# A change to a kernel

A Trainium2 kernel in raw Bass. Each change is traced through the code before it is run; then its result is given, and at the end why.

## The inputs

From the reference program:

~~~python
kernel_name = 'mk_flamingo_gated_d2_seqx_r2_d0c4ad'
~~~

The reference program's inputs, by name, type and shape:

~~~text
x: float32 [4, 1024, 1024]
ctx_2048: float32 [4, 1024, 1024]
g_xattn: float32 [2]
g_ffn: float32 [2]
L0_ffn_weight: float32 [1024, 1024]
L0_ffn_norm_weight: float32 [1024]
L1_ffn_router_w: float32 [1024, 8]
L1_ffn_Wa: float32 [8, 1024, 128]
L1_ffn_Wb: float32 [8, 128, 1024]
~~~

## The kernel

This version passes the check below. Parts that the changes do not touch are left out, as marked.

~~~python
from contextlib import ExitStack
import concourse.bass as bass
from concourse import mybir
P = 128
B, S, D = 4, 1024, 1024
TILES = B * S // P
PER_BATCH = S // P
KB = D // P
HALF = 512
E, RANK = 8, 128
HEAD_ROWS = 128
FP8_MAX, ACT_EPS, W_EPS = 448.0, 1e-4, 1e-6
# ... lines 13 to 16 left out
W_AMP = 2.0 ** 15
PROB_AMP = 1024.0
# ... lines 19 to 24 stand in the diff
TINY = 1e-17
F32, F16, BF16 = mybir.dt.float32, mybir.dt.float16, mybir.dt.bfloat16
U32, U16 = mybir.dt.uint32, mybir.dt.uint16
ALU = mybir.AluOpType
# ... lines 29 to 48 stand in the diff
    def at(self, tile, k=None, shift=0):
        return tile * self.per + (self.per * shift + (self.per if k is None else k))
def flamingo_two_layers(nc, x, ctx_in, g_xattn, g_ffn, w0, gamma, router_w, wa, wb, out):
# ... lines 52 to 59 left out
    with ExitStack() as stack:
        def sb(name, shape, dt=F32):
            return stack.enter_context(nc.sbuf_tensor(name, shape, dt))
        def signal(name, per=1):
            return Signal(stack.enter_context(nc.semaphore(name)), per)
# ... lines 65 to 74 stand in the diff
        gate_in, gate = sb("gate_in", [P, 4]), sb("gate", [P, 4])
        neg_half, neg_one = sb("neg_half", [P, TILES]), sb("neg_one", [P, 1])
        half_pow = sb("half_pow", [P, TILES])
        head_tab = sb("head_tab", [P, TILES, 3])
        row_tab = sb("row_tab", [P, TILES, 2])
# ... lines 80 to 84 left out
        def small(n=1):
            used[0] += n
            return tiny[:, used[0] - n:used[0]]
        def quarters(ap):
            return ap.rearrange("p (a n) -> p a n", n=D)
# ... lines 90 to 98 stand in the diff
        WST = [slot[11], slot[12]]
        RAW = [slot[11][:], slot[12][:], slot[3][:]]
        ident = slot[13][:, 0:P]
        rw_raw = slot[13][:, P:P + KB * E].rearrange("p (k e) -> p k e", k=KB)
        ones = slot[13][:, 256:256 + P]
# ... lines 104 to 110 stand in the diff
        def raw(kind, r):
# ... lines 112 to 122 stand in the diff
        cjunk = slot[13][:, HALF + 2 * BK:HALF + 3 * BK]
# ... lines 124 to 130 stand in the diff
        wsum, wmax = small(), small()
        wsc, winv, wam, winvs, wamp, wab, ocol, rcol = (
            small(), small(), small(3), small(3), small(3), small(),
            small(), small())
# ... lines 135 to 144 left out
        PT = probs[:].rearrange("p (h k m) -> p h k m", h=2, k=2 * KB)
        def halves(ap):
            return ap[:, 0:D], ap[:, D:2 * D]
        KHL, VHL = [halves(k) for k in K2], [halves(v) for v in V2]
# ... lines 149 to 156 left out
        lg0, lg1, lgt, top8, placef, lone, lmask, lexp, lpick, comb, experts = (small(E) for i in range(11))
        place = sb("place", [P, E], U32)
        lneg, lsum, linv = small(), small(), small()
        sc = stack.enter_context(nc.psum_tensor("sc", [P, 2, D], F32))
# ... lines 161 to 170 stand in the diff
        def spread(ap, n=P):
            return ap.unsqueeze(2).to_broadcast([P, ap.shape[1], n])
        const_in, ids, gates, rw_in = signal("const_in", 16), signal("ids"), signal("gates"), signal("rw_in", 16)
# ... lines 174 to 182 stand in the diff
                                         signal("x_q"))
        x_d, x_hi, x_lo, x_turned = signal("x_d", 3), signal("x_hi"), signal("x_lo"), signals("x_turned", 2, 32)
        mm1, e_x1, x1_out, e_st, e_sq, e_max = (signal("mm1"), signal("e_x1"), signal("x1_out", 16), signal("e_st"),
                                                signal("e_sq"), signal("e_max"))
        st_in, st_red = signals("st_in", 2, 16), signal("st_red")
        wf_dve, wf_pe, wf_pool = signal("wf_dve"), signal("wf_pe"), signal("wf_pool")
# ... lines 189 to 218 left out
        def after(eng, sig, tile, k=None):
            if tile >= 0:
                eng.wait_ge(sig.sem, sig.at(tile, k))
# ... lines 222 to 231 stand in the diff
            b, i = divmod(m, PER_BATCH)
            ring = c_in[m % C_RING]
            eng.dma_start(C[m % C_RING][:, r * P:(r + 1) * P], c_sets[b, i * CHUNK + r]).then_inc(ring.sem, 16)
# ... lines 235 to 242 stand in the diff
            for g, (first, count) in enumerate(C_GROUPS):
                if first <= m < first + count:
                    eng.wait_ge(c0_in[g].sem, c0_in[g].at(0))
# ... lines 246 to 251 left out
        def _(sp):
            def load_c(m):
                count = C_PAIRS.get(m, 1)
# ... lines 255 to 257 left out
                if count == 2:
                    for k in range(KB):
                        load_c_columns(sp, m, count, k, c_in[m % C_RING])
                else:
                    for r in range(CHUNK):
                        load_c_rows(sp, m, r)
# ... lines 264 to 270 stand in the diff
            sp.dma_start(gamma_b[:], gamma.partition_broadcast(P)).then_inc(const_in.sem, 16)
            sp.dma_start(rw_raw, router_w.rearrange("(k p) e -> p k e", p=P)).then_inc(rw_in.sem, 16)
# ... lines 273 to 400 left out
        def _(pool):
            pool.memset(ident, 0.0).then_inc(ids.sem, 1)
            pool.memset(neg_half[:], -0.5)
            pool.memset(ones, 1.0).then_inc(ids.sem, 1)
# ... lines 405 to 413 stand in the diff
            def x_rstd(n):
                i = n % 2
                pool.wait_ge(x_st.sem, x_st.at(n))
                after(pool, x_rs, n - 1)
                pool.tensor_scalar(xa_[:], xmv[:, i, 1:2], LN_EPS, 1.0, ALU.add, ALU.mult).then_inc(x_ra.sem, 1)
                pool.wait_ge(x_ra.sem, x_ra.at(n))
                pool.tensor_tensor(xrstd[:, i:i + 1], xa_[:], neg_half[:, 0:1], ALU.pow).then_inc(x_rs.sem, 1)
            def x_low(n):
                pool.wait_ge(x_q.sem, x_q.at(n))
                pool.wait_ge(x_d.sem, x_d.at(n))
                if n >= 2:
                    pool.wait_ge(x_turned[n % 2].sem, x_turned[n % 2].at(n // 2 - 1))
                pool.tensor_tensor(blocks(XHL[n % 2][1]), blocks(XQ[n % 2]), spread(xdl[:, n % 4]), ALU.mult)\
                    .then_inc(x_lo.sem, 1)
            def x_round(n):
# ... lines 429 to 439 stand in the diff
                pool.tensor_scalar(head_tab[:, heads, 0], crh[:], AMP, 1.0, ALU.mult, ALU.mult).then_inc(cf_tab.sem, 1)
                pool.tensor_scalar(head_tab[:, heads, 1], cham[:], HEAD_ROWS ** -0.5 / (AMP * AMP), 1.0, ALU.mult,
                                   ALU.mult).then_inc(cf_tab.sem, 1)
                pool.tensor_scalar(head_tab[:, heads, 2], cham[:], gate[:, 1:2], 1.0 / (AMP * PROB_AMP), ALU.mult,
# ... lines 444 to 446 left out
            def weight_roots():
                pool.wait_ge(wf_dve.sem, 4)
                pool.tensor_tensor(wfin[:, 1:3], wfin[:, 1:3], half_pow[:, 0:2], ALU.pow).then_inc(wf_root.sem, 1)
# ... lines 450 to 458 left out
            def weight_factors():
                pool.wait_ge(wf_dve.sem, 10)
                pool.tensor_scalar(wamp[:], winvs[:], AMP, 1.0, ALU.mult, ALU.mult).then_inc(wf_pool.sem, 1)
                pool.tensor_tensor(wab[:], wam[:, 0:1], wam[:, 1:2], ALU.mult).then_inc(wf_pool.sem, 1)
                pool.tensor_scalar(rcol[:], wam[:, 2:3], 1.0 / (AMP * AMP), 1.0, ALU.mult, ALU.mult).then_inc(wf_pool.sem, 1)
                pool.tensor_scalar(wgate[:], wsc[:], gate[:, 2:3], 1.0 / QP, ALU.mult, ALU.mult).then_inc(wf_pool.sem, 1)
                pool.wait_ge(wf_pool.sem, 2)
                pool.tensor_scalar(ocol[:], wab[:], gate[:, 3:4], 1.0 / (AMP ** 3 * HID_SHRINK), ALU.mult,
                                   ALU.mult).then_inc(wf_pool.sem, 1)
            for n in range(X_EARLY):
                x_rstd(n)
# ... lines 470 to 492 stand in the diff
            pool.wait_ge(go.sem, 1)
            def ln_factors(n, st, p, mv, a, rs, nb):
                pool.wait_ge(st.sem, st.at(n))
                pool.tensor_scalar(a[:], mv[:, 1:2], LN_EPS, 1.0 / (AMP * AMP), ALU.add, ALU.mult).then_inc(p.sem, 1)
# ... lines 497 to 503 left out
            def hidden_low(n, h):
                half = slice(h * HALF, (h + 1) * HALF)
# ... lines 506 to 521 left out
            for n in range(-1, TILES + 1):
# ... lines 523 to 546 left out
                    hidden_low(n - 1, 1)
                if cur:
# ... lines 549 to 557 stand in the diff
                                       scale=factors[:, k:k + 1])
                a.then_inc(sig.sem, 1)
            def centre(n):
# ... lines 561 to 563 left out
                after(act, x_q, n - 3)
                act.activation(XC[n % 3][:], XP[n % X_RING], ACT.Identity, bias=xmv[:, i, 0:1], scale=-1.0)\
# ... lines 566 to 596 stand in the diff
                if r >= KB // 2:
                    act.wait_ge(w_lo_set.sem, w_lo_set.at(KB // 2 - 1))
                act.activation(raw(0, r), raw(0, r), ACT.Identity, scale=winv[:]).then_inc(w_n.sem, 1)
                act.activation(wa_hi[:, r, :], raw(1, r), ACT.Identity, scale=wamp[:, 0:1]).then_inc(w_hi_set.sem, 1)
                act.activation(wb_hi[:, r, :], raw(2, r), ACT.Identity, scale=wamp[:, 1:2]).then_inc(w_hi_set.sem, 1)
            def weight_stat(t):
                act.wait_ge(st_in[t % 2].sem, st_in[t % 2].at(t // 2))
                act.activation(WST[t % 2][:], WST[t % 2][:], ACT.Abs if t < KB else ACT.Square,
                               accum_out=wst[:, t:t + 1]).then_inc(st_red.sem, 1)
            for n in range(X_EARLY):
                centre(n)
            for n in range(X_EARLY):
# ... lines 609 to 636 stand in the diff
            def key_high(n):
                act.wait_ge(kx_in.sem, kx_in.at(n))
                act.activation(KHL[n % 2][0], KX[:], ACT.Identity, scale=head_tab[:, n, 0:1]).then_inc(k_hi.sem, 1)
# ... lines 640 to 673 left out
            def hidden_high(n, h):
                half = slice(h * HALF, (h + 1) * HALF)
# ... lines 676 to 720 left out
        def _(pe):
# ... lines 722 to 740 stand in the diff
                w = j // PER_BATCH % 2
                hi, lo = XT[j % 2]
                for k in ks:
                    cols = slice(k * P, (k + 1) * P)
                    for lhs, rhs, start, stop in ((hi, w_hi[w], k == 0, False), (hi, w_lo[w], False, False),
                                                  (lo, w_hi[w], False, k == KB - 1)):
                        for h in range(2):
                            mm = pe.matmul(sc[:, j % 2, h * HALF:(h + 1) * HALF], lhs[:, cols],
                                           rhs[:, k, h * HALF:(h + 1) * HALF], start=start, stop=stop)
# ... lines 750 to 778 stand in the diff
            pe.transpose(g_spread, wide[0:1, :], ident[0:1, 0:1]).then_inc(g_pe.sem, 1)
            pe.wait_ge(go.sem, 1)
            def three_pass_half(a, h, l_hi, l_lo, r_hi, r_lo, ks=range(KB)):
                cols = slice(h * HALF, (h + 1) * HALF)
                for k in ks:
# ... lines 784 to 786 left out
                    mm = pe.matmul(accs[:, a, :], lhs_lo, r_hi[:, k, cols], start=False, stop=k == KB - 1)
                return mm
            def scores(n, c):
# ... lines 790 to 799 left out
                for i, j, start, stop in ((0, 0, True, False), (0, 1, False, False), (1, 0, False, True)):
                    for h in range(2):
                        mm = pe.matmul(sc[:, c % 2, h * HALF:(h + 1) * HALF], q[i][:, c * P:(c + 1) * P],
                                       k[j][:, h * HALF:(h + 1) * HALF], start=start, stop=stop)
                mm.then_inc(s_sc.sem, 1)
            def values(n, h, ks):
# ... lines 806 to 814 left out
                for j in ks:
# ... lines 816 to 818 left out
                    mm = pe.matmul(accs[:, ACC_V, :], v[1][:, cols], PT[:, h, j, :], start=False, stop=j == KB - 1)
                if ks[-1] == KB - 1:
                    mm.then_inc(s_pv.sem, 1)
            def ternary(n):
# ... lines 823 to 825 left out
                for h in range(2):
                    for k in range(KB):
                        mm = pe.matmul(accs[:, ACC_TERN + h, :], Q2T[:, k * P:(k + 1) * P],
# ... lines 829 to 839 left out
            def hidden(n, h, ks):
# ... lines 841 to 845 left out
                mm = three_pass_half((ACC_H0, ACC_H1)[h], h, MTHL[0], MTHL[1], wa_hi, wa_lo, ks)
                if ks[-1] == KB - 1:
                    mm.then_inc(h_mm.sem, 1)
            def output(n, h, ks):
# ... lines 850 to 855 left out
                mm = three_pass_half((ACC_O0, ACC_O1)[h], h, HTHL[0], HTHL[1], wb_hi, wb_lo, ks)
# ... lines 857 to 894 left out
        def _(dve):
            def half_stats(src, h, st, sig):
                dve.bn_stats(st[:, 6 * h:6 * h + 6], src[:, h * HALF:(h + 1) * HALF]).then_inc(sig.sem, 1)
            def row_stats(src, st, mv, sig, n):
                for h in range(2):
# ... lines 900 to 922 stand in the diff
                after(dve, x_st, n - 1)
                row_stats(XP[n % X_RING], xst, xmv[:, i], x_st, n)
            def x_max(n):
# ... lines 926 to 946 stand in the diff
                dve.scalar_tensor_tensor(out=hi, in0=d, scalar=SPLIT7, in1=xt2[:], op0=ALU.mult,
                                         op1=ALU.subtract).then_inc(x_d.sem, 1)
                dve.wait_ge(x_d.sem, x_d.at(n, 2))
                dve.tensor_tensor(lo, d, hi, ALU.subtract).then_inc(x_d.sem, 1)
# ... lines 951 to 955 left out
            def c_widest(b):
                dve.wait_ge(ca_max.sem, ca_max.at(PER_BATCH * (b + 1) - 1))
                dve.tensor_reduce(cmx[:], cam[:, b % 2, :], AX.X, ALU.max).then_inc(cf_wide.sem, 1)
                dve.wait_ge(ids.sem, 4)
                dve.wait_ge(cf_wide.sem, cf_wide.at(b, 1))
                dve.tensor_scalar(wide, ones, cmx[:], None, ALU.mult).then_inc(cf_wide.sem, 1)
            def c_factors(b):
# ... lines 963 to 970 left out
                dve.tensor_tensor_reduce(out=cjunk, in0=csafe, in1=own_block, scale=1.0, scalar=0.0, op0=ALU.mult,
                                         op1=ALU.max, accum_out=cown[:]).then_inc(cf_d.sem, 1)
                dve.wait_ge(cf_d.sem, cf_d.at(b, 3))
# ... lines 974 to 979 stand in the diff
                dve.reciprocal(crh[:], cham[:]).then_inc(cf_d.sem, 1)
                dve.reciprocal(crb[:], cbm[:]).then_inc(cf_d.sem, 1)
                dve.wait_ge(cf_d.sem, cf_d.at(b, 8))
# ... lines 983 to 987 left out
                dve.scalar_tensor_tensor(out=cdh[:], in0=cdq[:], scalar=SPLIT7, in1=ct2[:], op0=ALU.mult,
                                         op1=ALU.subtract).then_inc(cf_d.sem, 1)
                dve.wait_ge(cf_d.sem, cf_d.at(b, 11))
                dve.tensor_tensor(cdl[:], cdq[:], cdh[:], ALU.subtract).then_inc(cf_d.sem, 1)
# ... lines 992 to 1000 stand in the diff
                dve.wait_ge(mm1.sem, mm1.at(n))
                if n % PER_BATCH == 0:
                    dve.wait_ge(cf_tab.sem, cf_tab.at(b))
                dve.scalar_tensor_tensor(out=XP[n % X_RING], in0=sc[:, n % 2, :], scalar=ecol[:, b:b + 1], in1=XP[n % X_RING],
                                         op0=ALU.mult, op1=ALU.add, accum_out=esum[:, i:i + 1]).then_inc(e_x1.sem, 1)
                dve.wait_ge(e_x1.sem, e_x1.at(n))
# ... lines 1007 to 1013 stand in the diff
                dve.wait_ge(rw_in.sem, 16)
                dve.tensor_reduce(wfin[:, 0:1], wst[:, 0:KB], AX.X, ALU.add).then_inc(wf_dve.sem, 1)
                dve.tensor_reduce(wfin[:, 1:2], wst[:, KB:2 * KB], AX.X, ALU.max).then_inc(wf_dve.sem, 1)
                dve.tensor_reduce(wfin[:, 2:3], wst[:, 2 * KB:3 * KB], AX.X, ALU.max).then_inc(wf_dve.sem, 1)
                dve.tensor_reduce(wfin[:, 3:4], rw_raw, AX.XY, ALU.max, apply_absolute_value=True)\
                   .then_inc(wf_dve.sem, 1)
# ... lines 1020 to 1026 stand in the diff
                dve.tensor_scalar(wide[0:1, :], ones[0:1, :], wsum[0:1, :], None, ALU.mult).then_inc(wf_dve.sem, 1)
            def weight_factors():
                dve.wait_ge(wf_pe.sem, 2)
                dve.tensor_scalar(wsc[:], w_spread[:, 0:1], 1.0 / (D * D), SCALE_EPS, ALU.mult, ALU.max)
                dve.tensor_scalar(wam[:], w_spread[:, 1:4], TINY, None, ALU.max).then_inc(wf_dve.sem, 1)
                dve.wait_ge(wf_dve.sem, 9)
                dve.reciprocal(winv[:], wsc[:])
                dve.reciprocal(winvs[:], wam[:]).then_inc(wf_dve.sem, 1)
            def router_split():
                dve.wait_ge(wf_pool.sem, 5)
                dve.tensor_scalar(rw_hl[:, :, 0:E], rw_raw, wamp[:, 2:3], None, ALU.mult).then_inc(wf_dve.sem, 1)
                dve.wait_ge(wf_dve.sem, 11)
                dve.scalar_tensor_tensor(out=rw_hl[:, :, E:2 * E], in0=rw_raw, scalar=wamp[:, 2:3],
                                         in1=rw_hl[:, :, 0:E], op0=ALU.mult, op1=ALU.subtract).then_inc(wf_dve.sem, 1)
            def ternary_round(r):
                dve.wait_ge(w_n.sem, w_n.at(r))
                w = raw(0, r)
                dve.tensor_scalar(w, w, 1.0, -1.0, ALU.min, ALU.max).then_inc(w_clip.sem, 1)
                dve.wait_ge(w_clip.sem, w_clip.at(r))
                after(dve, w_turned, r - 1)
                dve.tensor_scalar(W0T, w, ROUND_INT, ROUND_INT, ALU.add, ALU.subtract).then_inc(w_tern.sem, 1)
            def weight_low(r):
                dve.wait_ge(w_hi_set.sem, w_hi_set.at(r))
                for kind, t, hi, col in ((1, wa_lo, wa_hi, 0), (2, wb_lo, wb_hi, 1)):
                    dve.scalar_tensor_tensor(out=t[:, r, :], in0=raw(kind, r), scalar=wamp[:, col:col + 1], in1=hi[:, r, :],
                                             op0=ALU.mult, op1=ALU.subtract).then_inc(w_lo_set.sem, 1)
# ... lines 1053 to 1057 left out
            for n in range(X_EARLY):
                x_max(n)
# ... lines 1060 to 1104 stand in the diff
            dve.wait_ge(g_pe.sem, 1)
            dve.tensor_reduce(gone[0:1, :], g_turn, AX.X, ALU.max).then_inc(g_dve.sem, 1)
# ... lines 1107 to 1140 left out
            def key_low(n):
                dve.wait_ge(k_hi.sem, k_hi.at(n))
                hi, lo = KHL[n % 2]
# ... lines 1144 to 1279 left out
~~~

## The check

Each version is built for the chip and then run in the instruction-level simulator with its race detector on. The run must end, and the outputs must be finite and agree with the reference within bounds. A version can fail by a data race, a semaphore race, a deadlock, NaN or inf, wrong values, a read of memory that it has not written, or a refusal by the build. The simulator fills memory that was never written with NaN and refuses most reads of bytes that still belong to an earlier tile.

## Change 1, to the kernel above

~~~diff
--- before.py
+++ after.py
@@ -19,6 +19,7 @@
 HID_SHRINK = 2.0 ** -12
 ROUND_INT = 1.5 * 2.0 ** 23
 ROUND_FP8 = 1.5 * 2.0 ** 20
+STEP_FP8 = 2.0 ** 20
 FP8_MIN_NORMAL = 2.0 ** -6
 EXP_MASK = 0x7F80
 SPLIT7 = 2.0 ** 17 + 1.0
@@ -29,20 +30,19 @@
 ACT = mybir.ActivationFunctionType
 AX = mybir.AxisListType
 ds = bass.ds
-FIRST, LAST = -11, TILES + 1
-C_SCALE, C_ROUND, C_FILL, C_EVICT, C_MAX = 11, 10, 9, 8, 19
+FIRST, LAST = -10, TILES + 1
+C_ABS, C_ROUND, C_FILL, C_MAX = 10, 9, 8, 19
 PREP = 24
-X_RING, C_RING = 7, 11
+X_RING, C_RING = 7, 12
 GROUPS, GROUP_ROWS, CHUNK = 16, 64, 8
-TABLE_STEPS = tuple(PER_BATCH * b - 11 for b in range(1, B))
-C_BEFORE_TURN = {b: PER_BATCH * b - 11 + C_EVICT if b else -1 for b in range(B)}
-W_TURN_AFTER = PREP - 3 + C_EVICT
+HALF_CHUNK = CHUNK // 2
+TABLE_STEPS = tuple(PER_BATCH * b - C_ABS for b in range(1, B))
+C_GROUPS = ((0, 4), (4, 4), (8, 3), (11, 1))
+C_PAIRS = {12: 2, 13: 0, 14: 2, 15: 0}
 STAT_STEPS = 21
-C_GROUPS = ((0, 4), (4, 4), (8, 3))
-C_PAIRS = {11: 2, 12: 0, 13: 2, 14: 0}
 X_EARLY, NORM_COLS = 2, 4
 PREP_TILES = (25, 26, 27)
-FILL_HI, FILL_LO = 2.0 ** 6, 2.0 ** 14
+FILL = 2.0 ** 8
 class Signal:
     def __init__(self, sem, per):
         self.sem, self.per = sem, per
@@ -65,10 +65,11 @@
         def signals(name, n, per=1):
             return [signal(f"{name}{i}", per) for i in range(n)]
         tern = sb("tern", [P, KB, D], F16)
-        wa_hi, wa_lo = sb("wa_hi", [P, KB, D], F16), sb("wa_lo", [P, KB, D], F16)
+        wa_both = sb("wa_both", [P, 2, KB, D], F16)
+        wa_hi, wa_lo = wa_both[:, 0], wa_both[:, 1]
         wb_hi, wb_lo = sb("wb_hi", [P, E, D], F16), sb("wb_lo", [P, E, D], F16)
         probs = sb("probs", [P, 2 * KB * D], F16)
-        arena = [probs[:, 0:KB * D], probs[:, KB * D:]] + [sb(f"arena{i}", [P, KB * D], F16) for i in range(2, 4)]
+        arena = [None, None] + [sb(f"arena{i}", [P, KB * D], F16) for i in range(2, 4)]
         slot = [sb(f"slot{i}", [P, D]) for i in range(14)]
         gamma_b = sb("gamma_b", [P, D])
         rw_hl = sb("rw_hl", [P, KB, 2 * E], F16)
@@ -90,9 +91,9 @@
         a2, a3 = quarters(arena[2][:].bitcast(F32)), quarters(arena[3][:].bitcast(F32))
         XP = [a2[:, i] for i in range(4)] + [a3[:, i] for i in range(3)]
         XS = a3[:, 3]
-        XSTEP, CSTEP = XS.bitcast(BF16)[:, 0:D], slot[3][:].bitcast(BF16)[:, 0:D]
+        XSTEP, CSTEP = [[t.bitcast(BF16)[:, i * D:(i + 1) * D] for i in range(2)] for t in (XS, slot[3][:])]
         XC = [slot[i] for i in range(3)]
-        SQ, GSQ = slot[4], slot[10]
+        GSQ = slot[10]
         XQ = lo_hi(slot[5])
         XHL = [lo_hi(slot[6]), lo_hi(slot[7])]
         XT = [lo_hi(slot[8]), lo_hi(slot[9])]
@@ -104,7 +105,7 @@
         wide = slot[13][:, 384:HALF]
         W0T = slot[13][:, HALF:D].bitcast(F16)
         rings = [quarters(t[:].rearrange("p e n -> p (e n)").bitcast(F32)) for t in (tern, wb_hi, wb_lo)]
-        C = [ring[:, i] for ring in rings for i in range(4)][:C_RING]
+        C = [ring[:, i] for ring in rings for i in range(4)][:C_RING - 1] + [slot[4][:]]
         CQ = lo_hi(rings[2][:, 3])
         RAW_EARLY = [rings[1][:, 2], rings[1][:, 3], rings[2][:, 2]]
         RAW_LATE = [XP[tile % X_RING] for tile in PREP_TILES]
@@ -112,11 +113,12 @@
             if r % 2 == 0:
                 return RAW[kind]
             return (RAW_EARLY if r < KB // 2 else RAW_LATE)[kind]
-        w_hi = [wa_hi[:], arena[0][:].rearrange("p (k n) -> p k n", k=KB)]
-        w_lo = [wa_lo[:], arena[1][:].rearrange("p (k n) -> p k n", k=KB)]
+        w_both = [wa_both[:], probs[:].rearrange("p (t k n) -> p t k n", t=2, k=KB)]
+        w_hi, w_lo = [w[:, 0] for w in w_both], [w[:, 1] for w in w_both]
         xst, xmv, xa_, xrstd = small(12), sb("xmv", [P, 2, 2]), small(), small(2)
-        xam, xsafe, xrec, xk = small(KB), sb("xsafe", [P, 2, KB]), small(KB), sb("xk", [P, 2, KB])
-        xt2, eps8, top8x = small(KB), small(KB), small(KB)
+        apart = [small(2 * KB).rearrange("p (k two) -> p k two", two=2)[:, :, 0] for i in range(6)]
+        xam, xrec, xsafe, xk = apart[0], apart[1], apart[2:4], apart[4:6]
+        xt2 = small(KB)
         xdh, xdl = (slot[13][:, 192 + i * 32:224 + i * 32].rearrange("p (a k) -> p a k", a=4) for i in range(2))
         BK = PER_BATCH * KB
         own_block, csafe = slot[13][:, HALF:HALF + BK], slot[13][:, HALF + BK:HALF + 2 * BK]
@@ -124,7 +126,7 @@
         cam = slot[13][:, HALF + 3 * BK:HALF + 3 * BK + 2 * PER_BATCH].rearrange("p (b i) -> p b i", b=2)
         diag = slot[13][:, D - 2 * P:D].bitcast(F16).rearrange("p (b n) -> p b n", b=2)
         cham, crh, cbm, crb = small(PER_BATCH), small(PER_BATCH), small(), small()
-        cmx, cown, crec, crk = small(), small(), small(), small(2)
+        cmx, cown, crec, crk, cstep = small(), small(), small(), small(2), small(2)
         cdq, ct2, cdh, cdl = small(), small(), small(), small()
         ecol = small(B)
         wst, wfin = small(3 * KB), small(4)
@@ -161,10 +163,10 @@
         accs = stack.enter_context(nc.psum_tensor("accs", [P, 4, HALF], F32))
         ACC_TERN, ACC_O1, ACC_R, ACC_O0, ACC_H1, ACC_V, ACC_H0 = 0, 0, 1, 2, 2, 3, 3
         c_spread = accs[:, 0, 0:P]
-        fills = accs[:].rearrange("p a n -> p (a n)")
-        filled = fills.rearrange("p (r t k s) -> p t k s r", r=CHUNK, t=2, k=KB)
-        w_out = [[w[b].rearrange("p k (s r) -> p k s r", s=GROUPS) for b in range(2)] for w in (w_hi, w_lo)]
-        w_turn, w_spread = accs[0:4, 2, 0:P], accs[:, 3, 0:4]
+        fills, SQ = (accs[:, i:i + 2, :].rearrange("p a n -> p (a n)") for i in (0, 2))
+        filled = fills.rearrange("p (r t n) -> p t n r", r=HALF_CHUNK, t=2)
+        w_out = [w.rearrange("p t k (s r) -> p t (k s) r", s=GROUPS) for w in w_both]
+        w_turn, w_spread = accs[0:4, 0, 0:P], accs[:, 1, 0:4]
         g_turn, g_spread = accs[0:1, 0, 0:P], accs[:, 1, 0:1]
         def blocks(ap):
             return ap.rearrange("p (k n) -> p k n", k=ap.shape[1] // P)
@@ -174,9 +176,9 @@
         gsq, blocked = signal("gsq"), signal("blocked")
         c0_in, c_in = signals("c0_in", len(C_GROUPS), 16 * KB), signals("c_in", C_RING, 16 * CHUNK)
         ca_max, cf_wide, cf_spread = signal("ca_max"), signal("cf_wide", 2), signal("cf_spread")
-        cf_d, cf_k, cf_diag, cf_tab = signal("cf_d", 12), signal("cf_k"), signal("cf_diag", 2), signal("cf_tab", 4)
-        c_v, c_u, c_q, c_fill, c_hi, c_lo = (signal(f"c_{n}") for n in ("v", "u", "q", "fill", "hi", "lo"))
-        c_s = signal("c_s", 2)
+        cf_d, cf_k, cf_diag, cf_tab = signal("cf_d", 12), signal("cf_k", 2), signal("cf_diag", 2), signal("cf_tab", 4)
+        c_a, c_s, c_u, c_q = (signal(f"c_{n}") for n in ("a", "s", "u", "q"))
+        c_fill, c_out = signal("c_fill", 2), signal("c_out", 2)
         x_in, x_st, x_ra, x_rs, x_xc = (signals("x_in", 2, 16), signal("x_st", 3), signal("x_ra"), signal("x_rs"),
                                         signal("x_xc"))
         x_am, x_k, x_v, x_s, x_u, x_q = (signal("x_am", 3), signal("x_k"), signal("x_v"), signal("x_s", 2), signal("x_u"),
@@ -222,10 +224,9 @@
         def is_x(n):
             return 0 <= n < TILES
         def maxima_of(j):
-            return [m for m in range(PER_BATCH, TILES)
-                    if j == (min(m - C_MAX + 1, -4) if m < 2 * PER_BATCH else m - C_MAX)]
+            return [m for m in range(PER_BATCH, TILES) if j == (m - C_MAX + 1 if m < 2 * PER_BATCH else m - C_MAX)]
         def stats_of(j):
-            return [t for t in range(3 * KB) if t * STAT_STEPS // (3 * KB) == j]
+            return [t for t in range(3 * KB) if j == (t - KB if t < KB else (t - KB) * STAT_STEPS // (2 * KB))]
         def is_c(m, start=0):
             return start <= m < TILES
         def load_c_rows(eng, m, r):
@@ -235,8 +236,11 @@
         def load_c_columns(eng, m, count, k, sig):
             b, i = divmod(m, PER_BATCH)
             at = m % C_RING
-            ring = (tern, wb_hi, wb_lo)[at // 4][:].rearrange("p e n -> p (e n)").bitcast(F32)
-            dst = ring[k::KB, (at % 4) * D:(at % 4 + count) * D].rearrange("p (r q) -> p r q", q=P)
+            if at == C_RING - 1:
+                ring, first = slot[4][:], 0
+            else:
+                ring, first = (tern, wb_hi, wb_lo)[at // 4][:].rearrange("p e n -> p (e n)").bitcast(F32), at % 4
+            dst = ring[k::KB, first * D:(first + count) * D].rearrange("p (r q) -> p r q", q=P)
             src = c_columns[b, k][:, i * CHUNK:(i + count) * CHUNK]
             eng.dma_start(dst, src).then_inc(sig.sem, 16)
         def c_loaded(eng, m):
@@ -264,7 +268,7 @@
             for n in range(X_EARLY):
                 sp.dma_start(XP[n], rows(x_rows, n)).then_inc(x_in[n].sem, 16)
             for g, (first, count) in enumerate(C_GROUPS):
-                for k in range(KB // 2):
+                for k in range(KB):
                     load_c_columns(sp, first, count, k, c0_in[g])
             sp.dma_start(gate_in[:, 0:2], g_xattn.partition_broadcast(P)).then_inc(const_in.sem, 16)
             sp.dma_start(gate_in[:, 2:4], g_ffn.partition_broadcast(P)).then_inc(const_in.sem, 16)
@@ -405,9 +409,7 @@
             for e in range(E):
                 pool.memset(experts[:, e:e + 1], float(e))
             pool.memset(neg_one[:], -1.0)
-            pool.memset(half_pow[:], 0.5)
-            pool.memset(eps8, ACT_EPS)
-            pool.memset(top8x, FP8_MAX).then_inc(ids.sem, 1)
+            pool.memset(half_pow[:], 0.5).then_inc(ids.sem, 1)
             pool.wait_ge(ids.sem, 3)
             pool.affine_select(out=ident, in_=ident, compare_op=ALU.not_equal, fill=1.0, base=0,
                                pattern=[[-1, P]], channel_multiplier=1).then_inc(ids.sem, 1)
@@ -429,11 +431,11 @@
                 pool.wait_ge(x_u.sem, x_u.at(n))
                 after(pool, x_hi, n - 2)
                 after(pool, x_lo, n - 2)
-                pool.tensor_tensor(XQ[n % 2], XC[n % 3][:], XSTEP, ALU.subtract).then_inc(x_q.sem, 1)
+                pool.tensor_tensor(XQ[n % 2], XC[n % 3][:], XSTEP[n % 2], ALU.subtract).then_inc(x_q.sem, 1)
             def c_round(m):
                 pool.wait_ge(c_u.sem, c_u.at(m))
                 after(pool, c_fill, m - 2)
-                pool.tensor_tensor(CQ[m % 2], C[m % C_RING], CSTEP, ALU.subtract).then_inc(c_q.sem, 1)
+                pool.tensor_tensor(CQ[m % 2], C[m % C_RING], CSTEP[m % 2], ALU.subtract).then_inc(c_q.sem, 1)
             def c_tables(b):
                 heads = slice(b * PER_BATCH, (b + 1) * PER_BATCH)
                 pool.wait_ge(cf_d.sem, cf_d.at(b, 8))
@@ -470,23 +472,24 @@
             for n in range(X_EARLY):
                 x_round(n)
                 x_low(n)
-            pool.wait_ge(gates.sem, 1)
-            c_tables(0)
             for j in range(FIRST, LAST + 1):
-                if is_x(j + 1) and j + 1 >= X_EARLY:
-                    x_low(j + 1)
-                if is_x(j + 4) and j + 4 >= X_EARLY:
-                    x_rstd(j + 4)
-                if j in TABLE_STEPS:
-                    c_tables((j + 11) // PER_BATCH)
-                if j == PREP - 1:
-                    weight_factors()
-                if j == PREP - 3:
-                    weight_roots()
                 if is_x(j + 2) and j + 2 >= X_EARLY:
                     x_round(j + 2)
                 if is_c(j + C_ROUND):
                     c_round(j + C_ROUND)
+                if is_x(j + 2) and j + 2 >= X_EARLY:
+                    x_low(j + 2)
+                if is_x(j + 4) and j + 4 >= X_EARLY:
+                    x_rstd(j + 4)
+                if j == -4:
+                    pool.wait_ge(gates.sem, 1)
+                    c_tables(0)
+                if j in TABLE_STEPS:
+                    c_tables((j + C_ABS) // PER_BATCH)
+                if j == PREP - 1:
+                    weight_factors()
+                if j == PREP - 4:
+                    weight_roots()
                 if PREP <= j < PREP + TILES // NORM_COLS - 1:
                     row_norms((j - PREP) * NORM_COLS, NORM_COLS)
             row_norms(TILES - NORM_COLS, NORM_COLS)
@@ -549,9 +552,6 @@
                     row_factor(n, 7)
         @block.scalar
         def _(act):
-            for g, (first, count) in enumerate(C_GROUPS):
-                for k in range(KB // 2, KB):
-                    load_c_columns(act, first, count, k, c0_in[g])
             def by_block(dst, src, factors, sig):
                 for k in range(KB):
                     a = act.activation(dst[:, k * P:(k + 1) * P], src[:, k * P:(k + 1) * P], ACT.Identity,
@@ -566,31 +566,31 @@
                    .then_inc(x_xc.sem, 1)
             def x_scale(n):
                 act.wait_ge(x_k.sem, x_k.at(n))
-                by_block(XC[n % 3], XC[n % 3], xk[:, n % 2], x_v)
+                by_block(XC[n % 3], XC[n % 3], xk[n % 2], x_v)
             def x_high(n):
                 act.wait_ge(x_q.sem, x_q.at(n))
                 act.wait_ge(x_d.sem, x_d.at(n, 2))
                 if n >= 2:
                     act.wait_ge(x_turned[n % 2].sem, x_turned[n % 2].at(n // 2 - 1))
                 by_block(XHL[n % 2][0], XQ[n % 2], xdh[:, n % 4], x_hi)
-            def c_scale(m):
+            def c_abs(m):
                 b, i = divmod(m, PER_BATCH)
                 if i == 0:
                     act.wait_ge(cf_k.sem, cf_k.at(b))
-                act.activation(C[m % C_RING], C[m % C_RING], ACT.Identity, scale=crk[:, b % 2:b % 2 + 1])\
-                   .then_inc(c_v.sem, 1)
-            def c_evict(m):
+                after(act, c_q, m - 2)
+                act.activation(CSTEP[m % 2], C[m % C_RING], ACT.Abs, scale=cstep[:, b % 2:b % 2 + 1]).then_inc(c_a.sem, 1)
+            def c_evict(m, half):
                 b, i = divmod(m, PER_BATCH)
-                act.wait_ge(c_fill.sem, c_fill.at(m))
+                act.wait_ge(c_fill.sem, c_fill.at(m, half + 1))
                 if i == 0:
                     after(act, mm1, (b - 1) * PER_BATCH - 1)
-                for part, (grain, sig) in enumerate(((FILL_HI, c_hi), (FILL_LO, c_lo))):
-                    act.activation(w_out[part][b % 2][:, :, :, i * CHUNK:(i + 1) * CHUNK], filled[:, part], ACT.Identity,
-                                   scale=1.0 / grain).then_inc(sig.sem, 1)
+                r = i * CHUNK + half * HALF_CHUNK
+                act.activation(w_out[b % 2][:, :, :, r:r + HALF_CHUNK], filled, ACT.Identity, scale=1.0 / FILL)\
+                   .then_inc(c_out.sem, 1)
             def x1_square(n):
                 act.wait_ge(e_st.sem, e_st.at(n))
                 after(act, e_max, n - 1)
-                act.activation(SQ[:], XP[n % X_RING], ACT.Square, bias=row_tab[:, n, 0:1],
+                act.activation(SQ, XP[n % X_RING], ACT.Square, bias=row_tab[:, n, 0:1],
                                accum_out=row_tab[:, n, 1:2]).then_inc(e_sq.sem, 1)
             def weight_high(r):
                 act.wait_ge(wp_in[r % 2].sem, wp_in[r % 2].at(r // 2))
@@ -609,28 +609,31 @@
                 x_scale(n)
             for n in range(X_EARLY):
                 x_high(n)
-            act.wait_ge(const_in.sem, 48)
-            act.activation(gate[:], gate_in[:], ACT.Tanh).then_inc(gates.sem, 1)
-            act.activation(GSQ[:], gamma_b[:], ACT.Square).then_inc(gsq.sem, 1)
             for j in range(FIRST, LAST + 1):
+                if j == -5:
+                    act.wait_ge(const_in.sem, 48)
+                    act.activation(gate[:], gate_in[:], ACT.Tanh).then_inc(gates.sem, 1)
+                    act.activation(GSQ[:], gamma_b[:], ACT.Square).then_inc(gsq.sem, 1)
                 if j == PREP:
                     act.wait_ge(wf_pool.sem, 5)
                     act.wait_ge(mm1.sem, mm1.at(PREP - 1))
                     act.wait_ge(c_q.sem, c_q.at(TILES - 1))
                 if is_x(j + 1) and j + 1 >= X_EARLY:
                     x_high(j + 1)
-                if is_c(j + C_EVICT):
-                    c_evict(j + C_EVICT)
+                if is_c(j + C_FILL):
+                    c_evict(j + C_FILL, 0)
+                if is_c(j + C_ABS):
+                    c_abs(j + C_ABS)
+                for t in stats_of(j):
+                    weight_stat(t)
                 if is_x(j + 3) and j + 3 >= X_EARLY:
                     x_scale(j + 3)
+                if is_c(j + C_FILL):
+                    c_evict(j + C_FILL, 1)
+                if is_x(j - 1):
+                    x1_square(j - 1)
                 if is_x(j + 4) and j + 4 >= X_EARLY:
                     centre(j + 4)
-                if is_c(j + C_SCALE):
-                    c_scale(j + C_SCALE)
-                if is_x(j - 1):
-                    x1_square(j - 1)
-                for t in stats_of(j):
-                    weight_stat(t)
                 if PREP <= j < PREP + KB:
                     weight_high(j - PREP)
             act.wait_ge(go.sem, 1)
@@ -722,19 +725,26 @@
             pe.wait_ge(ids.sem, 4)
             def c_spread_max(b):
                 pe.wait_ge(cf_wide.sem, cf_wide.at(b))
-                after(pe, c_lo, C_BEFORE_TURN[b])
+                after(pe, c_out, PER_BATCH * b - C_ABS - 1 + C_FILL)
                 pe.transpose(c_spread, wide, ident).then_inc(cf_spread.sem, 1)
-            def fill(m):
+            def fill(m, half):
                 b, i = divmod(m, PER_BATCH)
-                pe.wait_ge(c_q.sem, c_q.at(m))
-                after(pe, c_lo, m - 1)
-                if i == 0:
-                    pe.wait_ge(cf_diag.sem, cf_diag.at(b))
-                for turned_b, last in C_BEFORE_TURN.items():
-                    if m == last + 1:
-                        pe.wait_ge(cf_d.sem, cf_d.at(turned_b, 1))
-                for r in range(CHUNK):
-                    mm = pe.matmul(fills[:, 2 * r * P:2 * (r + 1) * P], CQ[m % 2][:, r * P:(r + 1) * P], diag[:, b % 2, :],
+                if half == 0:
+                    pe.wait_ge(c_q.sem, c_q.at(m))
+                    after(pe, c_out, m - 1)
+                    if i == 0:
+                        pe.wait_ge(cf_diag.sem, cf_diag.at(b))
+                    if m - C_FILL in TABLE_STEPS:
+                        pe.wait_ge(cf_d.sem, cf_d.at((m - C_FILL + C_ABS) // PER_BATCH, 1))
+                    if m - C_FILL == PREP - 2:
+                        pe.wait_ge(wf_dve.sem, 6)
+                    if m - C_FILL == PREP - 1:
+                        pe.wait_ge(wf_dve.sem, 10)
+                else:
+                    pe.wait_ge(c_out.sem, c_out.at(m, 1))
+                for i in range(HALF_CHUNK):
+                    r = half * HALF_CHUNK + i
+                    mm = pe.matmul(fills[:, 2 * i * P:2 * (i + 1) * P], CQ[m % 2][:, r * P:(r + 1) * P], diag[:, b % 2, :],
                                    start=True, stop=True)
                 mm.then_inc(c_fill.sem, 1)
             def product(j, ks):
@@ -750,29 +760,29 @@
                 return mm
             c_spread_max(0)
             for j in range(FIRST, TILES):
+                if is_c(j + C_FILL):
+                    fill(j + C_FILL, 0)
                 if is_x(j):
                     if j % PER_BATCH == 0:
-                        pe.wait_ge(c_lo.sem, c_lo.at(j + PER_BATCH - 1))
+                        pe.wait_ge(c_out.sem, c_out.at(j + PER_BATCH - 1))
                     pe.wait_ge(x_turned[j % 2].sem, x_turned[j % 2].at(j // 2))
                     after(pe, e_x1, j - 2)
                     product(j, range(KB // 2))
-                if j in TABLE_STEPS:
-                    c_spread_max((j + 11) // PER_BATCH)
+                if is_c(j + C_FILL):
+                    fill(j + C_FILL, 1)
+                if is_x(j):
+                    product(j, range(KB // 2, KB)).then_inc(mm1.sem, 1)
+                if j + 1 in TABLE_STEPS:
+                    c_spread_max((j + 1 + C_ABS) // PER_BATCH)
                 if j == PREP - 3:
                     pe.wait_ge(wf_dve.sem, 4)
                     pe.wait_ge(wf_root.sem, 1)
-                    pe.wait_ge(c_lo.sem, c_lo.at(W_TURN_AFTER))
+                    pe.wait_ge(c_out.sem, c_out.at(j + C_FILL))
                     pe.transpose(w_turn, wfin[:], ident).then_inc(wf_pe.sem, 1)
-                if j == PREP - 1:
+                if j == PREP - 2:
                     pe.wait_ge(wf_dve.sem, 8)
-                    pe.wait_ge(c_lo.sem, c_lo.at(TILES - 1))
+                    pe.wait_ge(c_out.sem, c_out.at(j + C_FILL))
                     pe.transpose(w_spread, wide[0:4, :], ident[0:4, 0:4]).then_inc(wf_pe.sem, 1)
-                if is_x(j):
-                    product(j, range(KB // 2, KB)).then_inc(mm1.sem, 1)
-                if is_c(j + C_FILL):
-                    if j + C_FILL == W_TURN_AFTER + 1:
-                        pe.wait_ge(wf_dve.sem, 6)
-                    fill(j + C_FILL)
             pe.wait_ge(g_dve.sem, 1)
             pe.transpose(g_turn, gmax[:], ident).then_inc(g_pe.sem, 1)
             pe.wait_ge(g_dve.sem, 3)
@@ -900,23 +910,30 @@
                     half_stats(src, h, st, sig)
                 dve.wait_ge(sig.sem, sig.at(n, 2))
                 dve.bn_aggr(mv, st[:]).then_inc(sig.sem, 1)
-            def round_step(v, s, v_sig, s_sig, n):
-                dve.wait_ge(v_sig.sem, v_sig.at(n))
-                dve.tensor_scalar(s.bitcast(U16), v.bitcast(U16)[:, 1::2], EXP_MASK, None,
-                                  ALU.bitwise_and).then_inc(s_sig.sem, 1)
-                dve.wait_ge(s_sig.sem, s_sig.at(n, 1))
-                dve.tensor_scalar(s, s, FP8_MIN_NORMAL, ROUND_FP8, ALU.max, ALU.mult).then_inc(s_sig.sem, 1)
-            def round_add(v, s, s_sig, u_sig, n):
-                dve.wait_ge(s_sig.sem, s_sig.at(n))
-                dve.tensor_tensor(v, v, s, ALU.add).then_inc(u_sig.sem, 1)
-            def x_round_start(n):
-                after(dve, x_q, n - 1)
-                round_step(XC[n % 3][:], XSTEP, x_v, x_s, n)
-                round_add(XC[n % 3][:], XSTEP, x_s, x_u, n)
-            def c_round_start(m):
-                after(dve, c_q, m - 1)
-                round_step(C[m % C_RING], CSTEP, c_v, c_s, m)
-                round_add(C[m % C_RING], CSTEP, c_s, c_u, m)
+            def x_mask(n):
+                dve.wait_ge(x_v.sem, x_v.at(n))
+                after(dve, x_q, n - 2)
+                dve.tensor_scalar(XSTEP[n % 2].bitcast(U16), XC[n % 3][:].bitcast(U16)[:, 1::2], EXP_MASK, None,
+                                  ALU.bitwise_and).then_inc(x_s.sem, 1)
+            def x_step(n):
+                s = XSTEP[n % 2]
+                dve.wait_ge(x_s.sem, x_s.at(n, 1))
+                dve.tensor_scalar(s, s, FP8_MIN_NORMAL, ROUND_FP8, ALU.max, ALU.mult).then_inc(x_s.sem, 1)
+            def x_add(n):
+                v = XC[n % 3][:]
+                dve.wait_ge(x_s.sem, x_s.at(n))
+                dve.tensor_tensor(v, v, XSTEP[n % 2], ALU.add).then_inc(x_u.sem, 1)
+            def c_step(m):
+                s = CSTEP[m % 2]
+                dve.wait_ge(c_a.sem, c_a.at(m))
+                dve.tensor_scalar(s, s, FP8_MIN_NORMAL * ROUND_FP8, None, ALU.max).then_inc(c_s.sem, 1)
+            def c_add(m):
+                b, i = divmod(m, PER_BATCH)
+                if i == 0:
+                    dve.wait_ge(cf_k.sem, cf_k.at(b))
+                dve.wait_ge(c_s.sem, c_s.at(m))
+                dve.scalar_tensor_tensor(out=C[m % C_RING], in0=C[m % C_RING], scalar=crk[:, b % 2:b % 2 + 1],
+                                         in1=CSTEP[m % 2], op0=ALU.mult, op1=ALU.add).then_inc(c_u.sem, 1)
             def x_stats(n):
                 i = n % 2
                 dve.wait_ge(x_in[i].sem, x_in[i].at(n // 2))
@@ -926,21 +943,19 @@
                 i = n % 2
                 dve.wait_ge(x_xc.sem, x_xc.at(n))
                 after(dve, x_k, n - 1)
-                after(dve, x_d, n - 1)
-                dve.tensor_reduce(xam[:], blocks(XC[n % 3][:]), AX.X, ALU.max, apply_absolute_value=True)\
+                after(dve, x_d, n - 2)
+                dve.tensor_reduce(xam, blocks(XC[n % 3][:]), AX.X, ALU.max, apply_absolute_value=True)\
                    .then_inc(x_am.sem, 1)
                 dve.wait_ge(x_am.sem, x_am.at(n, 1))
                 dve.wait_ge(x_rs.sem, x_rs.at(n))
-                dve.scalar_tensor_tensor(out=xsafe[:, i], in0=xam[:], scalar=xrstd[:, i:i + 1], in1=eps8, op0=ALU.mult,
-                                         op1=ALU.max).then_inc(x_am.sem, 1)
+                dve.tensor_scalar(xsafe[i], xam, xrstd[:, i:i + 1], ACT_EPS, ALU.mult, ALU.max).then_inc(x_am.sem, 1)
                 dve.wait_ge(x_am.sem, x_am.at(n, 2))
-                dve.reciprocal(xrec[:], xsafe[:, i]).then_inc(x_am.sem, 1)
+                dve.reciprocal(xrec, xsafe[i]).then_inc(x_am.sem, 1)
                 dve.wait_ge(x_am.sem, x_am.at(n, 3))
-                dve.scalar_tensor_tensor(out=xk[:, i], in0=xrec[:], scalar=xrstd[:, i:i + 1], in1=top8x, op0=ALU.mult,
-                                         op1=ALU.mult).then_inc(x_k.sem, 1)
-                x_factors(n)
+                dve.tensor_scalar(xk[i], xrec, xrstd[:, i:i + 1], FP8_MAX, ALU.mult, ALU.mult).then_inc(x_k.sem, 1)
             def x_factors(n):
-                d, hi, lo = xsafe[:, n % 2], xdh[:, n % 4], xdl[:, n % 4]
+                d, hi, lo = xsafe[n % 2], xdh[:, n % 4], xdl[:, n % 4]
+                after(dve, x_d, n - 1)
                 dve.scalar_tensor_tensor(out=xt2[:], in0=d, scalar=SPLIT7, in1=d, op0=ALU.mult,
                                          op1=ALU.subtract).then_inc(x_d.sem, 1)
                 dve.wait_ge(x_d.sem, x_d.at(n, 1))
@@ -974,6 +989,7 @@
                 dve.reciprocal(crec[:], cown[:]).then_inc(cf_d.sem, 1)
                 dve.wait_ge(cf_d.sem, cf_d.at(b, 4))
                 dve.tensor_scalar(crk[:, i:i + 1], crec[:], FP8_MAX, None, ALU.mult).then_inc(cf_k.sem, 1)
+                dve.tensor_scalar(cstep[:, i:i + 1], crec[:], FP8_MAX * STEP_FP8, None, ALU.mult).then_inc(cf_k.sem, 1)
                 dve.tensor_reduce(cham[:], csafe.rearrange("p (n k) -> p n k", k=KB), AX.X, ALU.max).then_inc(cf_d.sem, 1)
                 dve.tensor_reduce(cbm[:], csafe, AX.X, ALU.max).then_inc(cf_d.sem, 1)
                 dve.wait_ge(cf_d.sem, cf_d.at(b, 6))
@@ -992,9 +1008,9 @@
                 dve.wait_ge(cf_d.sem, cf_d.at(b, 12))
                 turned = ident.rearrange("p (s k) -> p k s", k=KB)
                 after(dve, c_fill, (b - 1) * PER_BATCH - 1)
-                for part, (col, grain) in enumerate(((cdh, FILL_HI), (cdl, FILL_LO))):
+                for part, col in enumerate((cdh, cdl)):
                     dve.tensor_scalar(diag[:, i, part * P:(part + 1) * P].rearrange("p (k s) -> p k s", k=KB), turned,
-                                      col[:], grain, ALU.mult, ALU.mult).then_inc(cf_diag.sem, 1)
+                                      col[:], FILL, ALU.mult, ALU.mult).then_inc(cf_diag.sem, 1)
                 dve.wait_ge(cf_diag.sem, cf_diag.at(b))
             def finish_x1(n):
                 b, i = n // PER_BATCH, n % 2
@@ -1007,7 +1023,7 @@
                 dve.tensor_scalar(row_tab[:, n, 0:1], esum[:, i:i + 1], -1.0 / D, None, ALU.mult).then_inc(e_st.sem, 1)
             def x1_max(n):
                 dve.wait_ge(e_sq.sem, e_sq.at(n))
-                dve.tensor_tensor_reduce(out=SQ[:], in0=SQ[:], in1=GSQ[:], scale=1.0, scalar=0.0, op0=ALU.mult,
+                dve.tensor_tensor_reduce(out=SQ, in0=SQ, in1=GSQ[:], scale=1.0, scalar=0.0, op0=ALU.mult,
                                          op1=ALU.max, accum_out=row_ab[:, n:n + 1]).then_inc(e_max.sem, 1)
             def weight_sums():
                 dve.wait_ge(st_red.sem, st_red.at(3 * KB - 1))
@@ -1020,7 +1036,7 @@
             def weight_widest():
                 dve.wait_ge(wf_pe.sem, 1)
                 dve.tensor_reduce(wmax[0:4, :], w_turn, AX.X, ALU.max).then_inc(wf_dve.sem, 1)
-                dve.tensor_reduce(wsum[0:1, :], accs[0:1, 2, 0:P], AX.X, ALU.add).then_inc(wf_dve.sem, 1)
+                dve.tensor_reduce(wsum[0:1, :], accs[0:1, 0, 0:P], AX.X, ALU.add).then_inc(wf_dve.sem, 1)
                 dve.wait_ge(wf_dve.sem, 6)
                 dve.tensor_scalar(wide[0:4, :], ones[0:4, :], wmax[0:4, :], None, ALU.mult).then_inc(wf_dve.sem, 1)
                 dve.wait_ge(wf_dve.sem, 7)
@@ -1060,45 +1076,55 @@
             for m in range(PER_BATCH // 2):
                 c_max(m)
             for n in range(X_EARLY):
-                x_round_start(n)
+                x_factors(n)
+                x_mask(n)
+                x_step(n)
+                x_add(n)
             for m in range(PER_BATCH // 2, PER_BATCH):
                 c_max(m)
             dve.wait_ge(blocked.sem, 1)
             c_widest(0)
             c_factors(0)
             for j in range(FIRST, LAST + 1):
-                if j == 1:
-                    dve.wait_ge(const_in.sem, 48)
-                    dve.wait_ge(gsq.sem, 1)
+                next_x = is_x(j + 2) and j + 2 >= X_EARLY
+                if j in TABLE_STEPS:
+                    c_factors((j + C_ABS) // PER_BATCH)
+                if j == PREP - 2:
+                    weight_widest()
+                if j == PREP - 1:
+                    weight_factors()
+                if j == PREP:
+                    router_split()
+                if next_x:
+                    x_factors(j + 2)
+                if is_c(j + C_ROUND):
+                    c_step(j + C_ROUND)
+                if next_x:
+                    x_mask(j + 2)
+                if is_c(j + C_ROUND):
+                    c_add(j + C_ROUND)
+                if next_x:
+                    x_step(j + 2)
+                    x_add(j + 2)
+                if PREP < j <= PREP + KB:
+                    ternary_round(j - PREP - 1)
+                    weight_low(j - PREP - 1)
                 if is_x(j + 3) and j + 3 >= X_EARLY:
                     x_max(j + 3)
+                if is_x(j - 2):
+                    if j == 2:
+                        dve.wait_ge(gsq.sem, 1)
+                    x1_max(j - 2)
+                if is_x(j - 1):
+                    finish_x1(j - 1)
                 if is_x(j + 4) and j + 4 >= X_EARLY:
                     x_stats(j + 4)
-                if is_x(j - 2):
-                    x1_max(j - 2)
-                if j == PREP - 1:
-                    weight_factors()
-                if is_x(j + 2) and j + 2 >= X_EARLY:
-                    x_round_start(j + 2)
-                if j in TABLE_STEPS:
-                    c_factors((j + 11) // PER_BATCH)
-                if is_c(j + C_ROUND):
-                    c_round_start(j + C_ROUND)
-                if is_x(j - 1):
-                    finish_x1(j - 1)
                 for m in maxima_of(j):
                     c_max(m)
                 if j + 1 in TABLE_STEPS:
-                    c_widest((j + 12) // PER_BATCH)
+                    c_widest((j + 1 + C_ABS) // PER_BATCH)
                 if j == STAT_STEPS - 1:
                     weight_sums()
-                if j == PREP - 3:
-                    weight_widest()
-                if j == PREP:
-                    router_split()
-                if PREP <= j < PREP + KB:
-                    ternary_round(j - PREP)
-                    weight_low(j - PREP)
             dve.wait_ge(g_pool.sem, g_pool.at(TILES // NORM_COLS - 1))
             dve.tensor_tensor_reduce(out=ejunk[:], in0=eab[:], in1=ec[:], scale=1.0, scalar=0.0, op0=ALU.mult,
                                      op1=ALU.max, accum_out=gmax[:]).then_inc(g_dve.sem, 1)
~~~

### Trace

1. Diff in order.
- Constants: FIRST -10, C_ABS/C_ROUND/C_FILL 10/9/8, C_RING 12, new C_GROUPS and C_PAIRS, one FILL of 2^8.
- Buffers: `wa_both`; `arena[0]`, `arena[1]` become None; CSTEP and XSTEP double; C[11] is slot[4]; SQ moves from slot[4] to PSUM accs banks 2-3; fills shrink to banks 0-1; w_turn and w_spread move to banks 0 and 1; `apart`, `cstep` come from `tiny`.
- Semaphores: c_v, c_hi, c_lo go; c_a, c_out (2) arrive; c_fill and cf_k become 2.
- `maxima_of` and `stats_of` move; column loads all go to SP.
- Pool: one ids increment moved, `c_tables(0)` moved to j = -4.
- ACT: `c_abs`, half evicts. PE: half fills. DVE: rounding split, loop reordered.

2. Loads. Group 3 is tile 11: `at == C_RING - 1` picks slot[4], first 0, rows k::8, 1024 columns. Each c0_in gets 8 × 16 = 128, equal to `at(0)`. Pairs 12,13 take slots 0,1 and 14,15 take slots 2,3, so neither crosses a ring. The rest of `c_loaded` and SP's reuse waits are left out.

3. Is each C tile measured before it is changed? m = 8..15 run at j = m-18 (-10..-3), m = 16..31 at m-19 (-3..12). `c_add(m)` is at m-9, later on the same DVE. c_max(31) at j=12 needs c_q(19), Pool j=10; c_max(23) at 4 needs c_q(11), j=2. `c_widest(1)` at j=-3 follows m=15, `c_widest(3)` at 13 follows m=31. No cycle.

4. Does the new rounding give the FP8 grid? The step is bf16 |v|·2^20. For |v| in [2^e, 2^(e+1)) the sum has ulp 2^(e-3), which is the three-bit mantissa grid. The largest unrounded bf16 mantissa leaves 2^(e+13) of headroom, far above v, so no binade is crossed. If bf16 rounds up to 2^(e+1), v lies within 2^-8 relative of it and rounds there anyway. A power-of-two step with negative v falls to a finer ulp, but v is then within 2^-8 of 2^e and still lands on it. The floor 1.5·2^14 has ulp 2^-9, the subnormal spacing, and is also right for e = -6. The values agree with the old masks.

5. CSTEP ordering. ACT: `after(act, c_q, m - 2)`, write, c_a; DVE waits c_a, floors, incs c_s; `c_add` waits c_s at 1 and cf_k; Pool waits c_u. cf_k rises by 2 per batch, so `at(b)` covers both crk and cstep. Overwriting cstep for b+2 follows DVE's wait on the last c_a of b.

6. Fill shapes. A half has four matmuls of 256 columns, 1024 fp32, two banks, none straddling. `filled` is [P,2,128,4]; `w_out[..][:, :, :, r:r+4]` is [P,2,128,4], since k step 1024 equals 16 s-steps of 64 and merges. Last r is 56+4, ending at 64. `w_both` t=0/1 matches the former hi/lo halves. FILL scales hi and lo alike and is divided out once; no range loss is visible at the printed scales.

7. Fill semaphores. Half 0 of m waits c_out of m-1 (2m), half 1 waits `c_out.at(m, 1)` = 2m+1; evicts wait c_fill 2m+1 and 2m+2. CQ reuse waits `c_fill, m - 2`. Evict into w_out[b%2] waits mm1(8(b-1)-1).

8. Can a step deadlock? At j, fill(j+8,0) needs c_q(j+8) (Pool j-1), which needs c_add (DVE j-1), which needs c_abs (ACT j-2). ACT's evict(j+8,1) needs PE half 1, which needs x_turned(j) and e_x1(j-2), both earlier. ACT c_abs of tile 8b needs `c_factors` at the head of DVE step 8b-10; that needs PE's transpose at the end of 8b-11, which waits c_out(8b-3), evicted by ACT in the same 8b-11. x_scale(j+3) needs x_max(j+3), which follows only waits on x_v(j+2), c_a(j+9), x_xc(j+3) from ACT j-1. x1_square(j-1) needs finish_x1(j-1) and x1_max(j-2), both before x_stats; centre(j+4) comes last. No loop.

9. PSUM banks. The Trainium skill's PSUM page makes any two engines on one bank × quadrant collide. Bank 0: c_spread is read under cf_d(b,1), which fill(8b-2,0) waits for at j = 8b-10; for b=0 fill(0) waits cf_diag(0). w_turn at j=21 follows c_out(29); fill(30) waits wf_dve 6, after both reduces. w_spread at j=22 follows c_out(30); fill(31) waits wf_dve 10, after wsc and wam. Before `go`, banks 2-3 hold only SQ: ACT waits e_max(n-1), DVE waits e_sq(n). DVE's one PSUM input plus GSQ in SBUF is legal; SQ is fp32.

10. x path. `x_factors(n)` reads xsafe[n%2], whose write was waited by x_am(n,2) in x_max(n); x_max's overwrite has x_d(n-2). `after(dve, x_d, n - 1)` guards xt2. xdh[n%4]: readers of n-4 precede through x_v and x_rs. XSTEP[n%2] waits x_q(n-2); each half is D bf16 of XS. The `apart` views are [P,8] with step 2, and `factors[:, k:k+1]` stays a [P,1] scalar.

11. Dropped waits. DVE's const_in wait goes; x1_max(0) at j=2 waits gsq, set after ACT's const_in wait. The ids increments still reach 3 before the affine_select.

12. Does the late `c_tables(0)` race with `c_factors(1)` at j=-2 overwriting cham? DVE has by then seen only c_q(4) from Pool, before c_tables(0). Ordering would need a cf_tab wait at the head of `c_factors`, lines 963-970, left out. Open, not a finding.

13. Weights. weight_stat j spans -8..19, before weight_sums at 20. Roots at 20 need wf_dve 4. ternary_round(7) is at j=32, inside LAST=33; weight_high(4) at 28 needs w_lo_set of round 3, DVE step 28, which needs only w_n(3). `tiny` grows by 66 columns; its width is left out.

14. No printed line fails. The riskiest new access is SQ and fills sharing accs with w_turn, closed by separate banks and `wf_dve.sem, 6` / `10`. The residual risk is the unseen cf_tab wait, SP's schedule and the tiny width. The forecast is a pass.

Verdict before the run: it passes the check (chance of passing: 71 in 100).

### Result

The version passed the check.

## Why change 1 passed

A near version deadlocked:

~~~text
DeadlockException: Deadlock detected!
simulate(): machine quiescent with 7 timeline(s) still parked — deadlock:
  Core 0: DVE waits for an instruction of its own.
  Core 0: DVE is stuck at I-18724 (TensorReduce, kernel.py:973): ca_max (Sem122) is 15 and must be >= 16. DVE I-18733 (TensorReduce, kernel.py:969) would add 1, but comes 5 instructions after this wait, on the same engine; 16 more instructions would add to it.
  Core 0: PL is stuck at I-2246 (EventSemaphore, just before kernel.py:438): c_u (Sem131) is 6 and must be >= 7. DVE I-18731 (TensorScalarPtr, kernel.py:935) would add 1, but comes 4 instructions after I-18724, where DVE is stuck; 25 more instructions would add to it.
[cut]
~~~

From that version to this one:

~~~diff
--- before.py
+++ after.py
@@ -1122,6 +1122,6 @@
                 for m in maxima_of(j):
                     c_max(m)
-                if j + 2 in TABLE_STEPS:
-                    c_widest((j + 2 + C_ABS) // PER_BATCH)
+                if j + 1 in TABLE_STEPS:
+                    c_widest((j + 1 + C_ABS) // PER_BATCH)
                 if j == STAT_STEPS - 1:
                     weight_sums()
~~~

The tight place is the batch-1 maximum. `maxima_of` runs c_max(8) to c_max(15) at j = m - 18, so the last falls at j = -3. `c_widest(1)` waits for `ca_max` at 16, which needs all sixteen maxima of tiles 0 to 15, and the same engine produces them. TABLE_STEPS is (-2, 6, 14), so `if j + 1 in TABLE_STEPS:` puts `c_widest(1)` at j = -3, after `for m in maxima_of(j):` has issued c_max(15). The wait can therefore be met.

The near version tests `j + 2`, which issues `c_widest(1)` at j = -4, when only c_max(0) to c_max(14) have been issued. Its message fits: DVE is stuck at I-18724 with `ca_max` 15 of 16, while I-18733, which would add 1, sits behind it on DVE. Pool's wait for `c_u` 7 follows, because c_add(6) also belongs to DVE's j = -3. Batches 2 and 3 would survive the earlier test: c_max(23) is at 4 and c_max(31) at 12, each issued before its `c_widest`.

The rule comes from the code and the message: an engine that issues in order cannot meet a wait whose increment it issues later.

The trace in hindsight. The forecast was right. Step 3 decided it: "`c_widest(1)` at j=-3 follows m=15", which is exactly what the near version breaks.

Step 8 is false in "follows only waits on x_v(j+2), c_a(j+9), x_xc(j+3)": at j = 22 `weight_widest()` waits `wf_pe.sem, 1` before x_max(25). PE gives that increment at 21, so no cycle follows. "centre(j+4) comes last" is also too broad: at j = 24 to 27 `weight_high(j - PREP)` follows it on ACT.

Step 12 is short by one in "seen only c_q(4)": by step 8's own chain, `c_factors(1)` needs PE's transpose, which waits c_out(5), and fill(5) waits c_q(5). Pool issues c_round(5) before `c_tables(0)` in its step -4, so the doubt stays.

Step 13 is false in "which needs only w_n(3)": that round also waits `w_clip`, `w_turned` of round 2 and `w_hi_set` of round 3. ACT sets `w_hi_set` of round 3 at step 27.

Steps 2, 12 and 13 left doubts on unseen lines: SP's schedule, a cf_tab wait, the width of tiny. The pass settles them for the checker only; no chip was run.

To carry over. When a software-pipelined loop's offsets move, compute for each wait on a counter that the same engine raises the step of its last increment, first batch included, and check that it is issued earlier in that engine's order.
